# A change to a kernel

A Trainium2 kernel in raw Bass for eight cores. Each change is traced through the code before it is run; then its result is given, and at the end why.

## The inputs

From the reference program:

~~~python
kernel_name = 'mk_prb_d1_jaxref_r4_0fa56d'
~~~

The reference program's inputs, by name, type and shape, before any split over the cores:

~~~text
L0_attn_hidden_states: float32 [1, 2048, 512]
L0_attn_Wq: float32 [512, 512]
L0_attn_Wk: float32 [512, 512]
L0_attn_Wv: float32 [512, 512]
L0_attn_Wo: float32 [512, 512]
L0_attn_Wg1: float32 [16, 512]
L0_attn_Wg2: float32 [512, 16]
L0_attn_o_norm_weight: float32 [16]
L0_ffn_A: float32 [8, 64, 512]
L0_ffn_B: float32 [8, 512, 64]
L0_ffn_Wr: float32 [8, 512]
L0_ffn_br: float32 [8]
~~~

## The kernel

This version passes the check below. Parts that the changes do not touch are left out, as marked.

~~~python
from contextlib import ExitStack
import numpy as np
import concourse.bass as bass
from concourse import mybir
CORES = 8
P = 128
S = 2048
D = 512
NH = 32
HD = 16
HH = HD // 2
CH = 64
# ... lines 13 to 16 left out
KT = D // P
ST = S // P
# ... lines 19 to 21 left out
QT = NQ // P
# ... lines 23 to 28 left out
HB = 4
NHB = NH // HB
# ... lines 31 to 48 left out
NP_ = len(RUN0)
# ... lines 50 to 96 left out
def wait(eng, sem, value):
    if value > 0:
        eng.wait_ge(sem, value)
def merge_after(h):
    if h in (NH - HB, NH):
        return h // HB - 1
    if HB < h < NH - HB and h % HB == 2:
        return h // HB - 1
    return None
assert [merge_after(_h) for _h in range(NH + 1) if merge_after(_h) is not None] == list(range(NHB))
def gates_at(h):
    bt = (h + 7) // HB
    return bt if (h + 7) % HB == 0 and 2 <= bt < NHB else None
S1_USES = []
for _h in range(NH):
    for _n in range(NP_):
        if _n == 2 and _h >= 2 and gates_at(_h - 2) is not None:
            S1_USES.append(("gates", gates_at(_h - 2)))
        S1_USES.append((_h, _n))
def s1_at(h, n):
    return S1_USES.index((h, n))
MISC_USES = [("low rank", 0), ("km turned", 0), ("km ordered", 0), ("logits", 0), ("km turned", 1), ("km ordered", 1), ("gates", 0), ("gates", 1), ("masks", 0),
             ("max", 0)]
for _h in range(NH + 1):
    if 1 <= _h + 1 < NH:
        MISC_USES.append(("max", _h + 1))
    if merge_after(_h) is not None:
        MISC_USES.append(("merge", merge_after(_h)))
# ... lines 125 to 130 left out
def build(nc, x, xt, xq, wqkv, wlr, wg2, wo, wa, wb, onorm, br, rope, ropeq, krows, cbias, fut, perm, identf, identb, tri,
# ... lines 132 to 138 left out
    with ExitStack() as ctx:
# ... lines 140 to 163 left out
        pick_sb = sb("pick_sb", [P, QT, NP_], F32)
        lr = sb("lr", [P, NQ], F32)
        vall = sb("vall", [P, NH * ST * VW], F32)
        v4 = vall[:].rearrange("p (h t w) -> p h t w", h=NH, t=ST)
# ... lines 168 to 217 left out
        mxp = carve("B", 2 * NP_).rearrange("p (s k) -> p s k", s=2)
        mxs = carve("B", QT * NP_).rearrange("p (t k) -> p t k", t=QT)
# ... lines 220 to 224 left out
        wo_sb = carve("B", KT * D).rearrange("p (k n) -> p k n", k=KT)
        xres = carve("B", QT * D).rearrange("p (t d) -> p t d", t=QT)
# ... lines 227 to 229 left out
        esum = carve("B", QT * D).rearrange("p (t d) -> p t d", t=QT)
        hm = stage[:, 0:KT, :]
        late = qstack[:].rearrange("p h c -> p (h c)").bitcast(F32)
        sq_at = [sq_first[:, NQ * i:NQ * (i + 1)] for i in range(NHB // 2)] + [late[:, NQ * i:NQ * (i + 1)] for i in range(NHB // 2)]
# ... lines 234 to 241 left out
        woh, wol = wh[:, 1], wl[:, 1]
# ... lines 243 to 262 left out
        ld_res = sem("ld_res")
        ld_b = sem("ld_b")
# ... lines 265 to 286 left out
        v_done = sem("v_done")
# ... lines 288 to 301 left out
        s1_read = sem("s1_read")
        mx_step = sem("mx_step")
        mx_ready = sem("mx_ready")
# ... lines 305 to 319 left out
        e_read = sem("e_read")
        res_ready = sem("res_ready")
# ... lines 322 to 338 left out
        wo_high = sem("wo_high")
        wo_split = sem("wo_split")
# ... lines 341 to 353 left out
        def lowest(ops, eng, v):
            wd = unit_width(v)
            eng.wait_ge(mid_done, v + 1)
            wait(eng, lo_done, v)
            ops.tensor_tensor(parts[:, v % 4, :, 2, 0:wd], rot[:, v % 4, :, 0:wd], parts[:, v % 4, :, 1, 0:wd],
                              ALU.subtract).then_inc(lo_done, 1)
        def residual(ops, eng, v):
# ... lines 361 to 363 left out
            wait(eng, ks_done, sum(1 for i in UNITS[:v + 1] if i[0]))
            wait(eng, res_done, v)
            ops.tensor_tensor(rot[:, v % 4, :, 0:wd], rot[:, v % 4, :, 0:wd], parts[:, v % 4, :, 0, 0:wd],
                              ALU.subtract).then_inc(res_done, 1)
        def masked(ops, eng, bt):
            eng.wait_ge(tk_step, 3 * bt + 3)
            mq = maskq[:, HB * bt:HB * bt + HB, :, :]
            ops.tensor_scalar(mq, ghit[:, :, :, 0:NCH], HIT, MASK, ALU.is_lt, ALU.mult).then_inc(mk_step, 1)
            eng.wait_ge(mk_step, bt + 1)
            ops.tensor_tensor(mq, mq, fut_sb[:].unsqueeze(1).broadcast_to((P, HB, QT, NCH)), ALU.add).then_inc(mask_ready, 1)
        @block.sync
        def _(sp):
# ... lines 376 to 403 left out
            for dst, src in ((idb[:], identb), (tri_sb[:], tri), (own_sb[:], own), (cbias_sb[:], cbias),
                             (fut_sb[:], fut), (pick_sb[:], pick)):
# ... lines 406 to 408 left out
            def load_parts(dst, src, done):
                for a, (r0, r1) in enumerate(PART_ROWS):
                    n = (r1 - r0) // HD
                    sp.dma_start(dst[r0:r1], src[a].unsqueeze(1).broadcast_to((HD, n) + tuple(src.shape[2:]))).then_inc(done, 16)
# ... lines 413 to 461 left out
            sp.dma_start(kstack[KR:P, :, :], krows.unsqueeze(1).broadcast_to((NCH, RING, S))).then_inc(ld_rows, 16)
# ... lines 463 to 481 left out
            sp.dma_start(xres, xqr).then_inc(ld_res, 16)
            for dst, src in ((sel_sb, sel), (means_sb, means), (onorm_sb, onorm), (wo_sb, wo)):
                sp.dma_start(dst, src).then_inc(ld_b, 16)
# ... lines 485 to 492 left out
        def _(pe):
# ... lines 494 to 505 left out
            def spread(n):
# ... lines 507 to 509 left out
                wait(pe, v_read, (0, 4, 8, 8)[n])
                wait(pe, folded, n)
                for t in range(4):
                    mm = pe.matmul(ps[:, ROW_BANK, t * P:(t + 1) * P], rstd[:, n, t:t + 1].broadcast_to((P, P)), idf[:],
# ... lines 514 to 522 left out
            def project_first(u):
                for k in range(KT):
                    pe.wait_ge(wl_done, k + 1)
                    pe.wait_ge(x_split, k + 1)
                    for half in range(2):
                        m = 2 * UNITS[u][1] + half
                        for a, b in ((wh, xh), (wl, xh), (wh, xl)):
                            mm = pe.matmul(pbank(u, half), a[:, 0, k, m * P:(m + 1) * P], b[:, 0, k, :],
                                           start=(k == 0 and a is wh and b is xh), stop=(k == KT - 1 and b is xl))
                mm.then_inc(proj_done, 1)
            def project_keys(u, half):
                w, g, n = UNITS[u]
                m = 2 * g + half
                if half == 0:
                    wait(pe, proj_read, u - 1)
                for k in range(KT):
# ... lines 539 to 541 left out
                    for a, b in ((wh, xh), (wl, xh), (wh, xl)):
                        mm = pe.matmul(pbank(u, half), a[:, 0, k, m * P:(m + 1) * P], b[:, n % 2, k, :],
                                       start=(k == 0 and a is wh and b is xh), stop=(k == KT - 1 and b is xl))
                if half == 1:
                    mm.then_inc(proj_done, 1)
            def project_queries(u):
                pe.wait_ge(ld_wq, 16)
                pe.wait_ge(xnq_ready, 1)
                wait(pe, proj_read, u - 1)
# ... lines 551 to 556 left out
            def v_tile(t):
# ... lines 558 to 564 left out
                wait(pe, v_read, t + 1 - len(V_BANKS))
                for k in range(KT):
                    for a, b in ((xh, wh), (xh, wl), (xl, wh)):
                        mm = pe.matmul(ps[:, V_BANKS[t % len(V_BANKS)], :], a[:, n % 2, k, at:at + P], b[:, 1, k, :],
                                       start=(k == 0 and a is xh and b is wh), stop=(k == KT - 1 and a is xl))
                mm.then_inc(v_done, 1)
            def misc_free(what, i):
                wait(pe, misc_read, misc_at(what, i))
# ... lines 573 to 593 left out
            def gates(bt):
                i = s1_at("gates", bt)
                wait(pe, s1_read, i - 1)
                if bt == NHB // 2:
# ... lines 598 to 608 left out
            def max_rows(h):
                heads = rows_of(h)
                pe.wait_ge(mask_ready, heads[-1] // HB + 1)
                pe.wait_ge(mx_ready, h + 1)
# ... lines 613 to 625 left out
            def piece(h, n):
                i = s1_at(h, n)
                wait(pe, s1_read, i - 1)
# ... lines 629 to 644 left out
            def scores(h, g):
                i = NG * h + g
                wait(pe, exp_done, i - 1)
                if i == 1:
                    pe.wait_ge(e_read, QT)
# ... lines 650 to 663 left out
            def values(h, g):
                i = NG * h + g
                pe.wait_ge(exp_done, i + 1)
                if g == 0:
                    wait(pe, pv_read, h)
# ... lines 669 to 739 left out
            def expert(t):
                if t == 0:
                    pe.wait_ge(sig_done, 2)
                    pe.wait_ge(xn_split, 1)
                for k in range(KT):
                    if t == 0:
                        pe.wait_ge(wa_split, k + 1)
                    for a, b in ((xnh, wah), (xnh, wal), (xnl, wah)):
                        mm = pe.matmul(ps[:, 2 + t, :], a[:, k, t * P:(t + 1) * P], b[:, k, :],
                                       start=(k == 0 and a is xnh and b is wah), stop=(k == KT - 1 and a is xnl))
                mm.then_inc(h_done, 1)
            def turn_hidden(t):
                pe.wait_ge(hw_done, t + 1)
                for j in range(KT):
                    mm = pe.transpose(ps[:, 4 + t, j * P:(j + 1) * P], hw[:, t, j * P:(j + 1) * P], idf[:])
                mm.then_inc(ht_done, 1)
            def expert_output(t, k):
                if k == 0:
                    pe.wait_ge(hm_done, t + 1)
                    pe.wait_ge(ld_wb, 16)
                mm = pe.matmul(ps[:, 4 + t, :], hm[:, k, t * P:(t + 1) * P], wb_sb[:, k, :], start=(k == 0), stop=(k == KT - 1))
                if k == KT - 1:
                    mm.then_inc(e_done, 1)
            expert(0)
            first_masks()
            expert(1)
            pe.wait_ge(v_read, ST)
            piece(0, 0)
            turn_hidden(0)
            piece(0, 1)
            piece(0, 2)
            turn_hidden(1)
            piece(0, 3)
            expert_output(0, 0)
            piece(0, 4)
            expert_output(0, 1)
            piece(1, 0)
            expert_output(0, 2)
            expert_output(0, 3)
            max_rows(0)
            piece(1, 1)
            expert_output(1, 0)
            piece(1, 2)
            expert_output(1, 1)
            piece(1, 3)
            expert_output(1, 2)
            piece(1, 4)
            expert_output(1, 3)
            def wide_at(j):
                b, at = ((0, 0), (0, NQ), (1, 0), (4, 0))[j]
                return ps[:, b, at:at + NQ]
            def mean_squares(batches):
                pe.wait_ge(s1_read, len(S1_USES))
                pe.wait_ge(sq_done, max(batches) + 1)
                for bt in batches:
                    r = 32 * (bt // 2)
                    mm = pe.matmul(ps[r:r + 32, 1, 0:NQ], means_sb[:, bt % 2, :], sq_at[bt], start=(bt % 2 == 0),
                                   stop=(bt % 2 == 1), tile_position=(0, r))
                mm.then_inc(ms_done, 1)
            def turn_squares():
                pe.wait_ge(ms_read, 1)
                rows = 32 * (KT - 1)
                for t in range(QT):
                    mm = pe.transpose(ps[:, 1, NQ + t * P:NQ + t * P + rows], ms_sb[0:rows, t * P:(t + 1) * P],
                                      idf[0:rows, 0:rows])
                mm.then_inc(ms_turned, 1)
            def last_mean_squares(e):
                pe.wait_ge(sq_done, NHB - 1 + e)
                if e == 0:
                    pe.wait_ge(exp_done, NG * NH)
                for t in range(QT):
                    mm = pe.matmul(ps[:, 2 + t, 0:2 * HB], sq_at[NHB - 2 + e][:, t * P:(t + 1) * P], means_sb[:, e, 0:2 * HB],
                                   start=(e == 0), stop=(e == 1))
                if e:
                    mm.then_inc(ms_done, 1)
            def widen(j):
                pe.wait_ge(norm_done, 1 if j < KT - 1 else 2)
                for t in range(QT):
                    mm = pe.transpose(wide_at(j)[:, t * P:(t + 1) * P],
                                      wide[:, t, P * j:P * j + P], idf[:])
# ... lines 820 to 826 stand in the diff
                else:
                    pe.wait_ge(last_split, 1)
                for a, b in ((zh, woh), (zh, wol), (zl, woh)):
                    mm = pe.matmul(ps[:, t, :], a[:, j, t * P:(t + 1) * P], b[:, j, :], start=(j == 0 and a is zh and b is woh),
                                   stop=(j == KT - 1 and a is zl))
                if j == KT - 1:
                    mm.then_inc(o_done, 1)
            for h in range(NH + 1):
                if h < NH:
                    scores(h, 0)
                if h + 2 < NH:
                    piece(h + 2, 0)
                if h >= 1:
                    values(h - 1, 1)
                if h + 2 < NH:
                    piece(h + 2, 1)
                if h >= 1:
                    values(h - 1, 2)
                if h == NH - 2:
                    mean_squares([0, 2, 4, 1, 3, 5])
                if h == NH:
                    last_mean_squares(0)
                if gates_at(h) is not None:
                    gates(gates_at(h))
                if h < NH:
                    scores(h, 1)
                    scores(h, 2)
                if h == NH - 2:
                    turn_squares()
                if h + 2 < NH:
                    piece(h + 2, 2)
                if h + 1 < NH:
                    max_rows(h + 1)
                if h + 2 < NH:
                    piece(h + 2, 3)
                if h == NH - 1:
                    for j in range(KT - 1):
                        widen(j)
                if h < NH:
                    values(h, 0)
                if h + 2 < NH:
                    piece(h + 2, 4)
                if merge_after(h) is not None:
                    merge(merge_after(h))
                if h == HB - 1:
                    pe.wait_ge(ld_b, 16 * 4)
            output(0, 0)
            last_mean_squares(1)
            output(0, 1)
            output(1, 0)
            widen(KT - 1)
            output(1, 1)
            for j in range(2, KT):
                for t in range(QT):
                    output(j, t)
        @block.scalar
        def _(act):
            def deviations(n):
                act.wait_ge(ln_step, 3 * n + 3)
                nc.scalar.activation(rstd[:, n, :], rstd[:, n, :], ACT.Sqrt).then_inc(ln_sqrt, 1)
            def token_high(b, k):
                if b == 0:
                    act.wait_ge(ld_xt0[k], 16)
                else:
                    act.wait_ge(ld_xt[b % 2], 16 * ((b + 1) // 2))
                if b > 1 and k == 0:
                    act.wait_ge(v_done, 4 * (b - 1))
                nc.scalar.copy(xh[:, b % 2, k, :], xt_of(b)[:, k, :]).then_inc(xh_done, 1)
            def weight_high(k):
                act.wait_ge(w_centred, k + 1)
                nc.scalar.copy(wh[:, 0, k, :], raw[:, 0, k, :]).then_inc(wh_done, 1)
            def query_rows():
                act.wait_ge(tp_done, 1)
                turned = ps[:, TURN_BANK:TURN_BANK + 2, :].rearrange("p b (k c) -> p (b k) c", c=NQ)
                nc.scalar.copy(xnq[:, :, 0:CH], turned[:, :, CH:2 * CH])
                nc.scalar.copy(xnq[:, :, CH:2 * CH], turned[:, :, 0:CH])
                nc.scalar.copy(xnq[:, :, 2 * CH:NQ], turned[:, :, 2 * CH:NQ]).then_inc(xnq_ready, 1)
            def v_copy(t):
                if t == 0:
                    act.wait_ge(ones_set, 1)
                if t % 4 == 0:
                    act.wait_ge(ln_inv, t // 4 + 1)
                act.wait_ge(v_done, t + 1)
# ... lines 910 to 989 left out
            for t in range(12, ST):
# ... lines 991 to 1002 left out
            def expert_sums(t):
                act.wait_ge(e_done, t + 1)
                nc.scalar.copy(esum[:, t, :], ps[:, 4 + t, :]).then_inc(e_read, 1)
# ... lines 1006 to 1013 left out
            def exponential(h, g):
                i = NG * h + g
                act.wait_ge(s2_done, i + 1)
                wait(act, pv_done, i - PROBS + 1)
# ... lines 1018 to 1024 left out
            def merged_rows(bt):
                act.wait_ge(misc_done, misc_at("merge", bt) + 1)
                nc.scalar.activation(sq_at[bt], MISC[:, 0:NQ], ACT.Square).then_inc(sq_done, 1)
                if bt == NHB - 1:
                    return
                wait(act, u_done, bt - 1)
# ... lines 1031 to 1035 left out
            for h in range(NH + 1):
                if h < NH:
                    exponential(h, 0)
                if h and merge_after(h - 1) is not None:
                    merged_rows(merge_after(h - 1))
# ... lines 1041 to 1050 left out
            merged_rows(NHB - 1)
# ... lines 1052 to 1055 left out
        def _(dve):
            def centre(k):
                dve.wait_ge(w_mean, 1)
                nc.vector.tensor_tensor(raw[:, 0, k, :], raw[:, 0, k, :], ps[:, W_MEAN[0], :], ALU.subtract).then_inc(w_centred, 1)
            def centre_pair(i):
                dve.wait_ge(w_mean, 2)
                nc.vector.tensor_tensor(raw[:, 1, 2 * i:2 * i + 2, :], raw[:, 1, 2 * i:2 * i + 2, :],
                                        ps[:, W_MEAN[1], :].unsqueeze(1).broadcast_to((P, 2, D)), ALU.subtract).then_inc(w_centred, 1)
            def statistics(n):
# ... lines 1065 to 1073 left out
                nc.vector.tensor_scalar(rstd[:, n, :], mv[:, :, 1], LN_EPS, None, ALU.add).then_inc(ln_step, 1)
# ... lines 1075 to 1077 left out
            def normalise_queries():
                dve.wait_ge(ln_inv, 1)
                for t in range(QT):
                    cp = nc.vector.tensor_scalar(x_sb[:, t, :], x_sb[:, t, :], mv[:, t, 0:1], rstd[:, 0, t:t + 1],
                                                 ALU.subtract, ALU.mult)
                cp.then_inc(xq_ready, 1)
            def fold(n):
                dve.wait_ge(ld_rope[n % 2], 16 * (n // 2 + 1))
                dve.wait_ge(spread_done, n + 1)
                nc.vector.tensor_tensor(cs[:, n % 2], cs[:, n % 2], ps[:, ROW_BANK, :].unsqueeze(1).broadcast_to((P, 2, BW)),
                                        ALU.mult).then_inc(folded, 1)
            def route():
# ... lines 1090 to 1093 left out
                nc.vector.tensor_tensor(
                    lg[:, :, 0:NE], MISC[:, 0:48].rearrange("p (t r) -> p t r", t=QT)[:, :, 16:16 + NE],
                    br_sb.unsqueeze(1).broadcast_to((P, QT, NE)), ALU.add).then_inc(misc_read, 1)
# ... lines 1097 to 1102 left out
                nc.vector.tensor_tensor(lexp, lg[:, :, 0:NE], lmax8[:, :, 0:1].broadcast_to((P, QT, NE)),
                                        ALU.subtract).then_inc(rt_step, 1)
            def route_weight():
                dve.wait_ge(rt_exp, 1)
                nc.vector.tensor_reduce(lsum, lexp, AX.X, ALU.add).then_inc(rt_step, 1)
# ... lines 1108 to 1112 left out
                nc.vector.scalar_tensor_tensor(out=ew[:], in0=lghit[:, :, 0:NE], scalar=HIT,
                                               in1=lsum.unsqueeze(2).broadcast_to((P, QT, NE)),
                                               op0=ALU.is_equal, op1=ALU.mult).then_inc(rt_step, 1)
            def weight_low(k):
                dve.wait_ge(wh_done, k + 1)
                nc.vector.tensor_tensor(wl[:, 0, k, :], raw[:, 0, k, :], wh[:, 0, k, :].bitcast(F32), ALU.subtract).then_inc(wl_done, 1)
            def token_low(b, k):
                n = KT * b + k
                dve.wait_ge(xh_done, n + 1)
                nc.vector.tensor_tensor(xl[:, b % 2, k, :], xt_of(b)[:, k, :], xh[:, b % 2, k, :].bitcast(F32),
                                        ALU.subtract).then_inc(x_split, 1)
            def rotate(u):
# ... lines 1125 to 1131 left out
                wait(dve, rot_done, u - 1)
# ... lines 1133 to 1140 left out
            def key_sums(v):
                w, g, n = UNITS[v]
                dve.wait_ge(rot_done, v + 1)
                nc.vector.tensor_reduce(ksum[:, 2 * g:2 * g + 2, 8 * n:8 * n + 8],
                                        rot[:, v % 4].rearrange("p a (c k) -> p a c k", k=CH), AX.X,
                                        ALU.add).then_inc(ks_done, 1)
# ... lines 1147 to 1164 left out
            rotate(1)
            key_sums(0)
            key_sums(1)
            statistics(2)
            for k in range(KT):
                token_low(2, k)
            inverse_deviations(2)
            fold(1)
            rotate(2)
            rotate(3)
            key_sums(2)
            key_sums(3)
            statistics(3)
            inverse_deviations(3)
            for k in range(KT):
                token_low(3, k)
            fold(2)
            rotate(4)
            key_sums(4)
            rotate(5)
            key_sums(5)
            fold(3)
            rotate(6)
            rotate(7)
            key_sums(6)
            rotate(8)
            def split_means(g):
                at = misc_at("km ordered", g)
                dve.wait_ge(misc_done, at + 1)
                here = slice(2 * g, 2 * g + 2)
                sums = MISC[:, 2 * g * NCH:(2 * g + 2) * NCH].rearrange("p (i c) -> p i c", i=2)
                nc.vector.tensor_scalar(kmp[:, here, 0, :], sums, 1.0 / CH, None, ALU.mult).then_inc(km_step, 1)
                dve.wait_ge(km_step, 4 * g + 1)
                nc.vector.scalar_tensor_tensor(out=kmean[:, here, :], in0=sums, scalar=1.0 / CH, in1=kmp[:, here, 0, :],
                                               op0=ALU.mult, op1=ALU.subtract).then_inc(km_step, 1)
                nc.vector.scalar_tensor_tensor(out=kmp[:, here, 1, :], in0=sums, scalar=1.0 / CH, in1=kmp[:, here, 0, :],
                                               op0=ALU.mult, op1=ALU.subtract).then_inc(misc_read, 1)
                dve.wait_ge(km_step, 4 * g + 2)
                dve.wait_ge(misc_read, at + 1)
                nc.vector.tensor_tensor(kmp[:, here, 2, :], kmean[:, here, :], kmp[:, here, 1, :], ALU.subtract).then_inc(km_step, 2)
            rotate(9)
            split_means(0)
            key_sums(8)
            route()
            residual(nc.vector, dve, NU - 1)
            split_means(1)
            lowest(nc.vector, dve, NU - 1)
            route_weight()
            dve.wait_ge(xn_high, 1)
            nc.vector.tensor_tensor(xnl, xnq[:], xnh.bitcast(F32), ALU.subtract).then_inc(xn_split, 1)
            nc.vector.memset(gate[:, :, :, NCH:GW], SENT)
            dve.wait_ge(ld_const, 16 * 6)
            def biased(bt):
                if bt < 2:
                    i, done, read, src = misc_at("gates", bt), misc_done, misc_read, MISC
                else:
                    i, done, read = s1_at("gates", bt), s1_done, s1_read
                    src = S1[i % 2]
                dve.wait_ge(done, i + 1)
                wait(dve, tk_step, 3 * bt)
                nc.vector.tensor_tensor(gate[:, :, :, 0:NCH], src[:, 0:HB * QT * NCH].rearrange("p (h t c) -> p h t c", h=HB, t=QT),
                                        cbias_sb[:].unsqueeze(1).broadcast_to((P, HB, QT, NCH)), ALU.add).then_inc(read, 1)
            def largest(bt, r):
                if r == 0 and bt < 2:
                    dve.wait_ge(misc_read, misc_at("gates", bt) + 1)
                elif r == 0:
                    dve.wait_ge(s1_read, s1_at("gates", bt) + 1)
                for t in range(QT):
                    cp = nc.vector.max(top8[:, r, t, :], gate[:, r, t, 0:NCH])
                if r == HB - 1:
                    cp.then_inc(tk_step, 1)
            def chosen(bt, r):
                if r == 0:
                    dve.wait_ge(tk_step, 3 * bt + 1)
                    nc.vector.memset(top8[:, :, :, TOPK:8], SENT).then_inc(tk_step, 1)
                    dve.wait_ge(tk_step, 3 * bt + 2)
                    wait(dve, mk_step, bt)
                for t in range(QT):
                    cp = nc.vector.match_replace(ghit[:, r, t, :], top8[:, r, t, :], gate[:, r, t, :], HIT)
                if r == HB - 1:
# ... lines 1245 to 1256 stand in the diff
                nc.vector.tensor_reduce(maskq[:, h, :, NCH - 1:NCH], mxs, AX.X, ALU.max).then_inc(mx_ready, 1)
            def weigh(t):
                dve.wait_ge(h_done, t + 1)
                dve.wait_ge(rt_step, 7)
                nc.vector.tensor_tensor(hw[:, t, :].rearrange("p (e r) -> p e r", e=NE),
                                        ps[:, 2 + t, :].rearrange("p (e r) -> p e r", e=NE),
                                        ew[:, t, :].unsqueeze(2).broadcast_to((P, NE, RANK)), ALU.mult).then_inc(hw_done, 1)
            for bt in range(2):
                biased(bt)
                for r in range(HB):
                    largest(bt, r)
                for r in range(HB):
                    chosen(bt, r)
                if bt == 0:
                    masked(nc.vector, dve, 0)
            dve.wait_ge(lo_done, NU)
            dve.sem_inc(b_init, 1)
            weigh(0)
# ... lines 1275 to 1281 stand in the diff
                piece(1, n)
            def wide_at(j):
                b, at = ((0, 0), (0, NQ), (1, 0), (4, 0))[j]
                return ps[:, b, at:at + NQ]
            def spread_heads(part, y, at):
                n = at.stop - at.start
                for t in range(QT):
                    cp = nc.vector.scalar_tensor_tensor(out=wide[:, t, HD * at.start:HD * at.stop].rearrange("p (n d) -> p n d", d=HD),
                                                        in0=part[:, t].unsqueeze(2).broadcast_to((P, n, HD)), scalar=1.5,
                                                        in1=y[:, t].unsqueeze(2).broadcast_to((P, n, HD)), op0=ALU.add, op1=ALU.mult)
                cp.then_inc(norm_done, 1)
            def inverse_roots():
                here = slice(0, 2 * HB * (KT - 1))
                x, minus_half, y = newton[:, 0, :, here], newton[:, 1, :, here], norm[:, :, here]
                sq = newton[:, 2, :, here]
                mean = ps[:, 1, NQ:2 * NQ].rearrange("p (t j n) -> p t j n", t=QT, n=32)[:, :, 0:KT - 1, 0:2 * HB]
                dve.wait_ge(ms_turned, 1)
                nc.vector.tensor_copy(x.rearrange("p t (j n) -> p t j n", j=KT - 1), mean)
                nc.vector.tensor_scalar(minus_half.rearrange("p t (j n) -> p t j n", j=KT - 1), mean, -0.5, None,
                                        ALU.mult).then_inc(root_step, 1)
                dve.wait_ge(root_step, 1)
                nc.vector.tensor_scalar(sq.bitcast(I32), x.bitcast(I32), 1, None, ALU.logical_shift_right).then_inc(root_step, 1)
                dve.wait_ge(root_step, 2)
                nc.vector.tensor_scalar(y.bitcast(I32), sq.bitcast(I32), -1, RSQRT_GUESS, ALU.mult, ALU.add).then_inc(root_step, 1)
                for i in range(3):
                    dve.wait_ge(root_step, 3 * i + 3)
                    nc.vector.tensor_tensor(sq, y, y, ALU.mult).then_inc(root_step, 1)
                    dve.wait_ge(root_step, 3 * i + 4)
                    nc.vector.tensor_tensor(sq, sq, minus_half, ALU.mult).then_inc(root_step, 1)
                    dve.wait_ge(root_step, 3 * i + 5)
                    if i < 2:
                        nc.vector.scalar_tensor_tensor(out=y, in0=sq, scalar=1.5, in1=y, op0=ALU.add, op1=ALU.mult).then_inc(root_step, 1)
                    else:
                        spread_heads(sq, y, here)
            def normed(j):
                dve.wait_ge(wide_done, max(j + 1, 2))
                if j < KT - 1:
                    dve.wait_ge(u_done, 2 * j + 2)
                else:
                    dve.wait_ge(last_step, 2)
                nc.vector.tensor_tensor(z[:, j, :], wide_at(j), u_sb[:, j, :], ALU.mult).then_inc(z_done, 1)
            def gate_last():
                dve.wait_ge(sq_done, NHB)
                dve.wait_ge(u_done, NHB - 1)
                nc.vector.scalar_tensor_tensor(out=merged[:, 1, :], in0=MISC[:, 0:NQ], scalar=onorm_sb[:, 1:2], in1=sig[:, KT - 1, :],
                                               op0=ALU.mult, op1=ALU.mult).then_inc(last_step, 1)
                dve.wait_ge(last_step, 1)
                nc.vector.tensor_tensor(u_sb[:, KT - 1, :], u_sb[:, KT - 1, :], merged[:, 1, :], ALU.add).then_inc(last_step, 1)
            def evacuate(h):
                dve.wait_ge(pv_done, NG * (h + 1))
                dve.wait_ge(misc_done, misc_at("merge", h // HB - 2) + 1)
                nc.vector.tensor_copy(stage[:, h % (2 * HB), :], PV).then_inc(pv_read, 1)
# ... lines 1334 to 1341 stand in the diff
                    maxima(h + 1)
                bt, step = (h + 7) // HB, (h + 7) % HB
                gating = 2 <= bt < NHB
                if gating and step == 0:
                    biased(bt)
                if gating:
                    for r in range(2 * (step % 2), 2 * (step % 2) + HB // 2):
                        if step < 2:
                            largest(bt, r)
                        else:
                            chosen(bt, r)
                for n in range(2, NP_):
                    if h + 2 < NH:
                        piece(h + 2, n)
                if NH - 2 <= h < NH:
                    evacuate(h - 1)
                if h == NH - 2:
                    dve.wait_ge(ms_done, 1)
                    nc.vector.tensor_copy(ms_sb[0:32 * (KT - 1), :], ps[0:32 * (KT - 1), 1, 0:NQ]).then_inc(ms_read, 1)
                    inverse_roots()
                if h == NH - 1:
                    for j in range(KT - 1):
                        normed(j)
            evacuate(NH - 1)
            gate_last()
            dve.wait_ge(root_done, 1)
            at = slice(2 * HB * (KT - 1), NH)
            nc.vector.reciprocal(norm[:, :, at], norm[:, :, at]).then_inc(last_step, 1)
            dve.wait_ge(last_step, 3)
            nc.vector.tensor_copy(wide[:, :, P * (KT - 1):].rearrange("p t (n d) -> p t n d", d=HD),
                                  norm[:, :, at].unsqueeze(3).broadcast_to((P, QT, 2 * HB, HD))).then_inc(norm_done, 1)
            normed(KT - 1)
            dve.wait_ge(last_high, 1)
            nc.vector.tensor_tensor(zl[:, KT - 1, :], z[:, KT - 1, :], zh[:, KT - 1, :].bitcast(F32), ALU.subtract).then_inc(last_split, 1)
            dve.wait_ge(res_ready, 1)
            for t in range(QT):
                dve.wait_ge(o_done, t + 1)
                nc.vector.tensor_tensor(osb[:, t, :], ps[:, t, :], xres[:, t, :], ALU.add).then_inc(o_read, 1)
        @block.gpsimd
        def _(pool):
            for i in range(2):
                pool.wait_ge(wh_done, KT + i + 1)
                nc.gpsimd.tensor_tensor(wl[:, 1, 2 * i:2 * i + 2, :].rearrange("p k n -> p (k n)"),
                                        raw[:, 1, 2 * i:2 * i + 2, :].rearrange("p k n -> p (k n)"),
                                        wh[:, 1, 2 * i:2 * i + 2, :].rearrange("p k n -> p (k n)").bitcast(F32),
                                        ALU.subtract).then_inc(wlv_done, 1)
            pool.wait_ge(wlv_done, 2)
            pool.wait_ge(wl_done, KT)
            pool.wait_ge(x_split, 2 * KT)
            pool.wait_ge(ln_step, 3 + 1)
            nc.gpsimd.memset(v4[:, :, :, HD:VW], 1.0).then_inc(ones_set, 1)
            def rotation_sums(u):
                wd = unit_width(u)
                pool.wait_ge(proj_read, u + 1)
                wait(pool, lo_done, u - 3)
                pr = prod[:, u % 2, :, 0:wd]
                nc.gpsimd.tensor_tensor(rot[:, u % 4, 0, 0:wd], pr[:, 0], pr[:, 1], ALU.subtract)
                nc.gpsimd.tensor_tensor(rot[:, u % 4, 1, 0:wd], pr[:, 2], pr[:, 3], ALU.add).then_inc(rot_done, 1)
            for n in range(2):
                u = first_unit(n)
                rotation_sums(u)
                rotation_sums(u + 1)
                for v in (u, u + 1):
                    residual(nc.gpsimd, pool, v)
                for v in (u, u + 1):
                    lowest(nc.gpsimd, pool, v)
            rotation_sums(4)
            residual(nc.gpsimd, pool, 4)
            rotation_sums(5)
            lowest(nc.gpsimd, pool, 4)
            rotation_sums(6)
            residual(nc.gpsimd, pool, 5)
            lowest(nc.gpsimd, pool, 5)
            rotation_sums(7)
            residual(nc.gpsimd, pool, 6)
            residual(nc.gpsimd, pool, 7)
            lowest(nc.gpsimd, pool, 6)
            lowest(nc.gpsimd, pool, 7)
            rotation_sums(8)
            rotation_sums(9)
            residual(nc.gpsimd, pool, 8)
            lowest(nc.gpsimd, pool, 8)
            pool.wait_ge(wa_high, 1)
            for k in range(KT):
                nc.gpsimd.tensor_tensor(wal[:, k, :], wa_sb[:, k, :], wah[:, k, :].bitcast(F32), ALU.subtract).then_inc(wa_split, 1)
            pool.wait_ge(ld_const, 16 * 6)
            masked(nc.gpsimd, pool, 1)
            pool.wait_ge(ld_res, 16)
            pool.wait_ge(e_read, QT)
            nc.gpsimd.tensor_tensor(xres, xres, esum, ALU.add).then_inc(res_ready, 1)
            def gated(bt):
                e, j = bt % 2, bt // 2
                if bt == 0:
                    pool.wait_ge(sig_done, 2)
                    pool.wait_ge(ld_b, 16 * 4)
                pool.wait_ge(misc_read, misc_at("merge", bt) + 1)
                nc.gpsimd.tensor_tensor(merged[:, e, :], merged[:, e, :], onorm_sb[:, e:e + 1].broadcast_to((P, NQ)),
                                        ALU.mult).then_inc(u_step, 1)
                pool.wait_ge(u_step, bt + j + 1)
                if e == 0:
                    nc.gpsimd.tensor_tensor(u_sb[:, j, :], merged[:, e, :], sig[:, j, :], ALU.mult).then_inc(u_done, 1)
                else:
# ... lines 1444 to 1466 stand in the diff
           L0_attn_o_norm_weight, L0_ffn_A, L0_ffn_B, L0_ffn_Wr, L0_ffn_br):
    import ml_dtypes
    import concourse.bacc as bacc
    from concourse.bass_utils import run_bass_kernel_spmd
    bf = ml_dtypes.bfloat16
    def tiled(w):
        return np.ascontiguousarray(w.reshape(KT, P, -1).transpose(1, 0, 2))
    x = np.asarray(L0_attn_hidden_states).reshape(NCH, CH, D)
    halves = np.arange(D).reshape(2, 16, 2, HH).transpose(0, 2, 1, 3).reshape(-1)
    wqkv = np.stack([tiled(np.asarray(L0_attn_Wq).T[:, halves]), tiled(np.asarray(L0_attn_Wk).T[:, halves]),
                     tiled(np.asarray(L0_attn_Wv).T)])
    wlr = tiled(np.concatenate([np.asarray(L0_attn_Wg1).T, np.asarray(L0_ffn_Wr).T], axis=1))
    inv = (np.float32(1.0) / np.float32(10000.0) ** (np.arange(0, HD, 2, dtype=np.float32) / np.float32(HD))).astype(np.float32)
    after = np.arange(CH)[None, :] > np.arange(CH)[:, None]
    tri = np.tile(np.where(after, MASK, 0.0), (2, 1)).astype(bf)
    full, none, late = np.full((CH, CH), MASK), np.zeros((CH, CH)), np.where(after.T, MASK, 0.0)
    own = np.stack([np.block([[full, late], [late, none]]),
                    np.block([[late, full], [none, late]])], axis=1).astype(bf)
    pick = np.full((P, QT, NP_), -SENT, np.float32)
    for half, run in enumerate((RUN0, RUN1)):
        for t, names in enumerate(("CD", "BA")):
            for n, (q, _) in enumerate(run):
                if q in names:
                    pick[CH * half:CH * half + CH, t, n] = 0.0
    sel = np.zeros((P, 2, 32), np.float32)
    means = np.zeros((P, 2, 32), np.float32)
    onorm = np.zeros((P, 2), np.float32)
    for e in range(2):
        for r in range(4):
            sel[32 * r:32 * r + HD, e, HD * e:HD * e + HD] = np.eye(HD)
            sel[32 * r + HD, e, HD - HD * e:2 * HD - HD * e] = 1.0
            means[32 * r + HD * e:32 * r + HD * e + HD, e, 2 * r + e] = 1.0 / HD
            means[32 * r + HD - HD * e, e, 2 * r + e] = RMS_EPS
            onorm[32 * r + HD * e:32 * r + HD * e + HD, e] = np.asarray(L0_attn_o_norm_weight).reshape(HD)
    rows = np.arange(D).reshape(KT, 2, HB, HD).transpose(0, 2, 1, 3).reshape(-1)
    shared = {
        "wqkv": wqkv, "wlr": wlr, "wg2": np.ascontiguousarray(np.asarray(L0_attn_Wg2).T[:, rows]),
        "wo": tiled(np.asarray(L0_attn_Wo).T[rows]), "wa": tiled(np.asarray(L0_ffn_A).reshape(NE * RANK, D).T),
        "wb": tiled(np.asarray(L0_ffn_B).transpose(0, 2, 1).reshape(NE * RANK, D)),
        "onorm": onorm, "br": np.asarray(L0_ffn_br),
        "identf": np.eye(P, dtype=np.float32), "identb": np.eye(P).astype(bf), "tri": tri, "own": own, "pick": pick,
        "sel": sel, "means": means,
    }
    def rotation(chunks):
        pos = (np.asarray(chunks)[:, None] * CH + np.arange(CH)).reshape(-1).astype(np.float32)
        ang = pos[None, :] * inv[:, None]
        return np.tile(np.stack([np.cos(ang), np.sin(ang)], axis=1), (16, 1, 1)).astype(np.float32)
    maps, queries = [], []
    for c in range(CORES):
        a, b, cc, d = c, 2 * CORES - 1 - c, 2 * CORES + c, 4 * CORES - 1 - c
        keys = [d, cc, b, a] + [n for n in range(NCH) if n not in (a, b, cc, d)]
        mine = [cc, d, b, a]
        gates = [n for n in range(NCH) if n != d] + [d]
        ids = np.asarray(gates)
        tok = np.repeat(np.asarray(mine).reshape(QT, 2), CH, axis=1).T
        future = ids[None, None, :] > tok[:, :, None]
        cbias = np.where(future, NEG, np.where(ids == tok[:, :, None], -NEG, 0.0)).astype(np.float32)
        krows = (ids[:, None] == np.repeat(keys, CH)[None, :]).astype(bf)
        krows[NCH - 1] = -1
        maps.append({
            "x": np.ascontiguousarray(x[keys].reshape(S, D)), "xt": tiled(x[keys].reshape(S, D).T), "xq": np.ascontiguousarray(x[mine].reshape(NQ, D)),
            "rope": rotation(keys), "ropeq": rotation(mine), "krows": krows, "cbias": cbias,
            "fut": np.where(future, MASK, 0.0).astype(bf),
            "perm": (np.asarray(keys)[:, None] == ids[None, :]).astype(np.float32), **shared})
        queries.append(mine)
    names = ["x", "xt", "xq", "wqkv", "wlr", "wg2", "wo", "wa", "wb", "onorm", "br", "rope", "ropeq", "krows", "cbias", "fut",
             "perm", "identf", "identb", "tri", "own", "pick", "sel", "means"]
    nc = bacc.Bacc("TRN2", target_bir_lowering=False, num_devices=CORES)
    args = [nc.dram_tensor(n, maps[0][n].shape, mybir.dt.from_np(maps[0][n].dtype), kind="ExternalInput").ap() for n in names]
    out = nc.dram_tensor("out", (NQ, D), F32, kind="ExternalOutput").ap()
    build(nc, *args, out)
    r = run_bass_kernel_spmd(nc, maps, core_ids=list(range(CORES)))
    y = np.empty((NCH, CH, D), np.float32)
    for c in range(CORES):
        y[queries[c]] = r.results[c]["out"].reshape(QT * 2, CH, D)
    return y.reshape(1, S, D)
~~~

## The check

Each version is built for the chip and then run in the instruction-level simulator with its race detector on. The run must end, and the outputs must be finite and agree with the reference within bounds. A version can fail by a data race, a semaphore race, a deadlock, NaN or inf, wrong values, a read of memory that it has not written, or a refusal by the build. The simulator fills memory that was never written with NaN and refuses most reads of bytes that still belong to an earlier tile.

## Change 1, to the kernel above

~~~diff
--- before.py
+++ after.py
@@ -820,7 +820,7 @@
                 mm.then_inc(wide_done, 1)
             def output(j, t):
                 if j == 0:
-                    pe.wait_ge(wo_split, 1)
+                    pe.wait_ge(wo_split, KT)
                     pe.wait_ge(z_done, KT - 1)
                 if j < KT - 1:
                     pe.wait_ge(z_split, j + 1)
@@ -1245,12 +1245,10 @@
                     cp.then_inc(tk_step, 1)
             def piece(h, n):
                 i = s1_at(h, n)
+                if n == 0 and h >= 2:
+                    dve.wait_ge(mx_step, h - 1)
                 dve.wait_ge(s1_done, i + 1)
                 nc.vector.tensor_reduce(mxp[:, h % 2, n:n + 1], S1[i % 2], AX.X, ALU.max).then_inc(s1_read, 1)
-            def maxima_own(h):
-                dve.wait_ge(s1_read, s1_at(h, NP_ - 1) + 1)
-                nc.vector.tensor_tensor(mxs, mxp[:, h % 2, :].unsqueeze(1).broadcast_to((P, QT, NP_)), pick_sb[:],
-                                        ALU.add).then_inc(mx_step, 1)
             def maxima(h):
                 dve.wait_ge(mx_step, h + 1)
                 dve.wait_ge(misc_done, masks_at(h) + 1)
@@ -1275,7 +1273,6 @@
             weigh(1)
             for n in range(NP_):
                 piece(0, n)
-            maxima_own(0)
             piece(1, 0)
             maxima(0)
             for n in range(1, NP_):
@@ -1334,8 +1331,6 @@
             for h in range(NH + 1):
                 if h + 2 < NH:
                     piece(h + 2, 0)
-                if h + 1 < NH:
-                    maxima_own(h + 1)
                 if h + 2 < NH:
                     piece(h + 2, 1)
                 if h + 1 < NH:
@@ -1444,23 +1439,34 @@
                     nc.gpsimd.tensor_tensor(merged[:, e, :], merged[:, e, :], sig[:, j, :], ALU.mult).then_inc(u_step, 1)
                     pool.wait_ge(u_step, bt + j + 2)
                     nc.gpsimd.tensor_tensor(u_sb[:, j, :], u_sb[:, j, :], merged[:, e, :], ALU.add).then_inc(u_done, 1)
-            for bt in range(2, NHB):
-                masked(nc.gpsimd, pool, bt)
-                if bt >= 3:
-                    gated(bt - 3)
-                if bt == 2:
-                    pool.wait_ge(ld_b, 16 * 4)
-                    pool.wait_ge(v_done, ST)
-                    nc.gpsimd.tensor_copy(woh, wo_sb).then_inc(wo_high, 1)
-                    pool.wait_ge(wo_high, 1)
-                    nc.gpsimd.tensor_tensor(wol, wo_sb, woh.bitcast(F32), ALU.subtract).then_inc(wo_split, 1)
             def split_quarter(j):
                 pool.wait_ge(z_done, j + 1)
                 nc.gpsimd.tensor_copy(zh[:, j, :], z[:, j, :]).then_inc(z_high, 1)
                 pool.wait_ge(z_high, j + 1)
                 nc.gpsimd.tensor_tensor(zl[:, j, :], z[:, j, :], zh[:, j, :].bitcast(F32), ALU.subtract).then_inc(z_split, 1)
-            for bt in range(NHB - 3, NHB - 1):
-                gated(bt)
+            def maxima_own(h):
+                pool.wait_ge(s1_read, s1_at(h, NP_ - 1) + 1)
+                wait(pool, mx_ready, h)
+                nc.gpsimd.tensor_tensor(mxs, mxp[:, h % 2, :].unsqueeze(1).broadcast_to((P, QT, NP_)), pick_sb[:],
+                                        ALU.add).then_inc(mx_step, 1)
+            def output_weights(k):
+                if k == 0:
+                    pool.wait_ge(ld_b, 16 * 4)
+                    pool.wait_ge(v_done, ST)
+                nc.gpsimd.tensor_copy(woh[:, k, :], wo_sb[:, k, :]).then_inc(wo_high, 1)
+                pool.wait_ge(wo_high, k + 1)
+                nc.gpsimd.tensor_tensor(wol[:, k, :], wo_sb[:, k, :], woh[:, k, :].bitcast(F32), ALU.subtract).then_inc(wo_split, 1)
+            maxima_own(0)
+            for h in range(NH):
+                if h + 1 < NH:
+                    maxima_own(h + 1)
+                bt = (h + 7) // HB
+                if h >= 2 and merge_after(h - 2) is not None:
+                    gated(merge_after(h - 2))
+                if h in range(HB + 1, HB + 1 + KT):
+                    output_weights(h - HB - 1)
+                if (h + 7) % HB == HB - 1 and 2 <= bt < NHB:
+                    masked(nc.gpsimd, pool, bt)
             for j in range(KT - 1):
                 split_quarter(j)
 def kernel(L0_attn_hidden_states, L0_attn_Wq, L0_attn_Wk, L0_attn_Wv, L0_attn_Wo, L0_attn_Wg1, L0_attn_Wg2,
~~~

### Trace

1. The diff, hunk by hunk:
- PE `output`, j == 0: the wait on `wo_split` rises from 1 to KT (4).
- DVE `piece`: for n == 0 and h >= 2, a new wait `mx_step >= h - 1` before writing `mxp[:, h % 2, ...]`.
- DVE `maxima_own` is removed. It wrote `mxs` from `mxp` and `pick_sb`, and incremented `mx_step`.
- DVE prologue and main loop: the calls `maxima_own(0)` and `maxima_own(h + 1)` go.
- Pool: the `bt` loop (masked, gated, whole-tensor wo split) becomes a loop over h with `maxima_own`, `gated`, `output_weights(k)` and `masked`. `split_quarter` stays, and runs last.

2. Count of `wo_split`. `output_weights(k)` runs for h in range(5, 9), so k = 0..3, with one increment each on `wo_high` and `wo_split`. The last value is 4, and PE waits for KT = 512 // 128 = 4. The inner wait `wo_high >= k + 1` covers the copy of slice k. `v_done >= ST` is kept at k == 0, before `wh[:, 1]` is overwritten. `ld_b >= 64` is kept as well. These counts agree.

3. Reuse of `mxp`. Two halves, h % 2. `piece(2, 0)` overwrites half 0, which Pool's `maxima_own(0)` reads; its wait is `mx_step >= 1`. `piece(17, 0)` waits for 16, meaning heads 0..15 are done, and half 1 was last used by head 15. `piece(31, 0)` waits for 30, covering head 29. Pieces n >= 1 come later on DVE's strict FIFO queue, behind that wait. The line `dve.wait_ge(mx_step, h - 1)` closes the overwrite.

4. Reuse of `mxs`. Pool writes it for head h after `wait(pool, mx_ready, h)`, i.e. after `maxima(h - 1)`, whose reduce reads `mxs` and increments `mx_ready`. `maxima(h)` waits `mx_step >= h + 1`. One buffer alternates correctly in both directions.

5. Does Pool see all of `mxp`? `s1_read >= s1_at(h, 4) + 1`. Printed increments of `s1_read` come from `piece` and `biased`, both on DVE in the order of `S1_USES`. For h = 0 the index is 4 and the wait is 5. `pick_sb` is among the six constants, and Pool has already waited `ld_const >= 96`. The operands are in SBUF, which GpSimd can access; no PSUM is involved.

6. The Pool loop in the steady state. `masked(bt)` runs where (h + 7) % 4 == 3: h = 4 gives bt 2, and h = 24 gives bt 7. At h = 4 it needs `tk_step >= 9`, which DVE reaches in its own trip 4 after `maxima(5)`; `maxima(5)` needs `maxima_own(5)`, which Pool issues before `masked(2)` in that trip. No cycle there. `chosen(3, 0)` on DVE at h = 7 needs `mk_step >= 3`, supplied by Pool trip 4.

7. `gated`. `merge_after` yields 0 at 6, 1 at 10, and so on to 5 at 26, then 6 at 28. Pool reaches `gated(0)` at h = 8, `gated(5)` at h = 28, `gated(6)` at h = 30. Seven calls in order, as `u_done >= NHB - 1` needs. ACT's `merged_rows(bt)` comes one trip after PE's merge, and waits only for `u_done >= bt - 1`. `normed(2)` needs `u_done >= 6`, given at Pool trip 28, before DVE's trip 31. The `split_quarter` calls come after all of that. No circular wait in this part from the printed lines. The bodies of `merge` and part of `merged_rows` are left out.

8. Now the start. Question: what stands ahead of `maxima_own(0)` on Pool's queue, now that DVE depends on it? After `masked(nc.gpsimd, pool, 1)` Pool executes, unchanged:
`pool.wait_ge(ld_res, 16)`
`pool.wait_ge(e_read, QT)`
then the `xres` add. Only then comes `maxima_own(0)`. QT is 2, since `mine` has four entries and is reshaped to (QT, 2). `e_read` is incremented in `expert_sums(t)`, once per t, after `act.wait_ge(e_done, t + 1)`. So Pool needs `e_done` to reach 2.

9. Who raises `e_done` to 2? `expert_output(t, k)` increments it when k == KT - 1. The second increment is `expert_output(1, 3)`, the last call of PE's prologue. Ahead of it in PE program order stand
`max_rows(0)`, `piece(1, 1)`, `expert_output(1, 0)`, and so on to `piece(1, 4)`.
`max_rows(0)` contains the unconditional `pe.wait_ge(mx_ready, h + 1)`, i.e. `mx_ready >= 1`. A wait on the sequencer stops everything behind it on that engine. The reorder window only advances LDWEIGHTS past matmuls already in flight, so it gives no way round.

10. Who raises `mx_ready` to 1? The reduce in `maxima(0)` on DVE. It begins with `dve.wait_ge(mx_step, h + 1)`, i.e. `mx_step >= 1`. DVE order is `weigh(1)`, `piece(0, 0..4)`, `piece(1, 0)`, `maxima(0)`. Formerly DVE's own `maxima_own(0)` came between and gave `mx_step` 1 without another engine. After the change the only printed increment of `mx_step` is in Pool's `maxima_own`.

11. The chain closes on itself:
- Pool is held at `e_read >= 2`.
- ACT's `expert_sums(1)` needs `e_done >= 2`.
- PE is held in `max_rows(0)` at `mx_ready >= 1`, before `expert_output(1, 3)`.
- DVE is held in `maxima(0)` at `mx_step >= 1`.
- Pool's `maxima_own(0)`, which would give `mx_step` 1, stands behind the `e_read` wait.
Values: `e_done` = 1, `mx_ready` = 0, `mx_step` = 0.

12. Could something break the ring? Only `expert_output(0, 3)` is issued before `max_rows(0)`, so one increment of `e_done` arrives and no more. The other `e_read` user, `scores` at i == 1, only waits. Printed code has no other increment of `mx_ready` or `mx_step`. In the old order Pool's `e_read` wait held only masks and gating work not needed this early (`masked(1)` is issued before it), so PE could proceed. No hunk moves the `xres` add or its waits. The cycle does not depend on timing.

13. Weighing. The handshakes for `mxp`, `mxs`, `wo_split`, masks and gating are consistent, and no earlier race appears in the printed lines. The startup ring Pool → ACT → PE → DVE → Pool is certain on every schedule and comes before the first scores. The forecast is that the run stops with engines waiting on each other for ever.

Verdict before the run: it deadlocks (chance of passing: 3 in 100).

### Result

The version deadlocked.

~~~text
DeadlockException: Deadlock detected!
simulate(): machine quiescent with 14 timeline(s) still parked — deadlock:
  Core 0: DVE waits for PL, PL waits for ACT, ACT waits for PE, PE waits for DVE.
  Core 0: DVE is stuck at I-5270 (EventSemaphore, just before kernel.py:1255): mx_step (Sem179) is 0 and must be >= 1. PL I-6034 (TensorTensor, kernel.py:1450) would add 1, but comes 1 instruction after I-6032, where PL is stuck; 31 more instructions would add to it.
  Core 0: PL is stuck at I-6032 (TensorTensor, kernel.py:1426): e_read (S
~~~

## Trying a fix

Step 11 found this ring: DVE at `mx_step` 0, needing 1; Pool at line 1426's `xres` add, before `maxima_own(0)` at line 1450. The message cuts off Pool's `e_read` values. The repair must issue `maxima_own(0)` before that add's `e_read` wait.

~~~diff
--- before.py
+++ after.py
@@ -1422,7 +1422,4 @@
             pool.wait_ge(ld_const, 16 * 6)
             masked(nc.gpsimd, pool, 1)
-            pool.wait_ge(ld_res, 16)
-            pool.wait_ge(e_read, QT)
-            nc.gpsimd.tensor_tensor(xres, xres, esum, ALU.add).then_inc(res_ready, 1)
             def gated(bt):
                 e, j = bt % 2, bt // 2
@@ -1458,4 +1455,7 @@
                 nc.gpsimd.tensor_tensor(wol[:, k, :], wo_sb[:, k, :], woh[:, k, :].bitcast(F32), ALU.subtract).then_inc(wo_split, 1)
             maxima_own(0)
+            pool.wait_ge(ld_res, 16)
+            pool.wait_ge(e_read, QT)
+            nc.gpsimd.tensor_tensor(xres, xres, esum, ALU.add).then_inc(res_ready, 1)
             for h in range(NH):
                 if h + 1 < NH:
~~~

`maxima_own(0)` needs only the five pieces of head 0, so `maxima(0)`, `max_rows(0)` and the last `expert_output` can follow and raise `e_read` to 2. `maxima_own(1)` stands behind the add, but PE's prologue needs no second `mx_step`. All counts stay the same. The residual risk is a fault in left-out lines, such as `rows_of` or the order on ACT, that the early stop hid; it looks small. Chance of passing: 88 in 100.

The patched version passed the check.

The run confirms that the ring is gone; it timed nothing, and the patched version was not run on a chip. The patch cures the fault and keeps the change whole. It gives up nothing at the `xres` add: `e_read` reaches 2 only behind PE's `max_rows(0)`, which waits through `maxima(0)` for `maxima_own(0)` and head 0's pieces, so the add could not start earlier in any case. "must issue" is too strong: issuing all four `expert_output(1, k)` calls on PE before `max_rows(0)`, with both `expert_sums` calls on ACT ahead of its own `max_rows(0)`, would also open the ring (not run). Moving only `max_rows(0)` behind `expert_output(1, 3)` would not: `piece(1, 3)` on PE waits for `s1_read` 7, which DVE's `piece(1, 1)` gives only behind `maxima(0)`.

## Why change 1 failed

An in-order queue makes each wait a condition for all the work behind it. Work must not stand behind a wait whose producer, in its own program order, comes after a wait that needs that work, directly or through other queues. The rule comes from the code's per-engine order. Before the change DVE ran `maxima_own(0)` itself, so PE's prologue did not depend on Pool's `e_read` wait. The hang guide of the Trainium skill lists an unsatisfiable set of semaphore waits as a cause of hangs, so a chip should hang too (not run).

The trace in hindsight. The trace's forecast was right. Steps 8 to 11 decided it, and the run of the patched version bears out the ring.

Step 12 is false in "held only masks and gating work": the old Pool queue also had the `woh`/`wol` split and `split_quarter` behind that wait. Step 7 is false in "waits only for `u_done >= bt - 1`": `merged_rows` also waits for `misc_done` of the merge. Neither touches the ring.

The counts in steps 2 to 10 recount correctly. Step 7 rested partly on the left-out bodies of `merge` and `merged_rows`, step 5 on left-out load increments. The patched version keeps the new handshakes for `mxp`, `mxs` and `wo_split`, so the simulator accepts them there.

To carry over. When work that another engine waits for is moved to a different queue, list every wait already ahead of it there, and follow each back through its producers' program order to see whether one needs the moved work.
